# A change to a kernel

A Trainium2 kernel in Tile for eight cores. Each change is traced through the code before it is run; then its result is given, and at the end why.

## The inputs

From the reference program:

~~~python
kernel_name = 'mk_seq_preln_d1_jaxref_r4_85e362'
_drawn_inputs = setup_float32
def setup_float32(seed: int=0):
    np.random.seed(seed)
    _w = jnp.asarray
    def _L0_attn_setup():
        import jax, jax.numpy as jnp
        import numpy as np
        B, S, D, H = (2, 512, 256, 16)
        HD = D // H
        key = jax.random.key(0)
        ks = jax.random.split(key, 5)
        return {'x': jax.random.normal(ks[0], (B, S, D), dtype=jnp.float32), 'qkv_w': jax.random.normal(ks[1], (3 * D, D), dtype=jnp.float32) * (1.0 / np.sqrt(D)), 'qkv_b': jax.random.normal(ks[2], (3 * D,), dtype=jnp.float32) * 0.02, 'proj_w': jax.random.normal(ks[3], (D, D), dtype=jnp.float32) * (1.0 / np.sqrt(D)), 'proj_b': jax.random.normal(ks[4], (D,), dtype=jnp.float32) * 0.02}
    _L0_attn_in = _L0_attn_setup()
    def _L0_ffn_setup():
        import jax, jax.numpy as jnp
        import numpy as np
        FP8_MAX = 448.0
        key = jax.random.key(0)
        k_x, k_w, k_b = jax.random.split(key, 3)
        B, S, IN, OUT = (4, 2048, 256, 256)
        x = jax.random.normal(k_x, (B, S, IN), dtype=jnp.float32)
        w_fp32 = jax.random.normal(k_w, (OUT, IN), dtype=jnp.float32)
        weight_fp8 = w_fp32.astype(jnp.float8_e4m3fn).astype(jnp.float32)
        bias = jax.random.normal(k_b, (OUT,), dtype=jnp.float32)
        input_scale = jnp.ones((1,), dtype=jnp.float32)
        weight_scale = jnp.ones((1,), dtype=jnp.float32)
        return {'x': x, 'weight_fp8': weight_fp8, 'bias': bias, 'input_scale': input_scale, 'weight_scale': weight_scale}
    _L0_ffn_in = _L0_ffn_setup()
    _d = {'L0_attn_x': _L0_attn_in['x'], 'L0_attn_qkv_w': _L0_attn_in['qkv_w'], 'L0_attn_qkv_b': _L0_attn_in['qkv_b'], 'L0_attn_proj_w': _L0_attn_in['proj_w'], 'L0_attn_proj_b': _L0_attn_in['proj_b'], 'L0_ffn_weight_fp8': _L0_ffn_in['weight_fp8'], 'L0_ffn_bias': _L0_ffn_in['bias'], 'L0_ffn_input_scale': _L0_ffn_in['input_scale'], 'L0_ffn_weight_scale': _L0_ffn_in['weight_scale']}
    _x0 = _d['L0_attn_x']
    _d['L0_attn_x'] = jax.random.normal(jax.random.fold_in(jax.random.key(0), 1), (16, 512, 256), dtype=_x0.dtype)
    del _x0
    return _d
def setup_float32(seed=0):
    import zlib
    import numpy as np
    out = dict(_drawn_inputs(seed))
    spreads = {}
    factors = {}
    for name, (base, spread) in spreads.items():
        noise = np.random.default_rng([zlib.crc32(name.encode()), seed]).standard_normal(out[name].shape)
        drawn = base * np.exp(spread * noise) if base else spread * noise
        out[name] = jnp.asarray(drawn.astype(out[name].dtype))
    for name, factor in factors.items():
        out[name] = (out[name] * factor).astype(out[name].dtype)
    return out
def setup_inputs():
    return {k: jnp.asarray(v).astype(jnp.bfloat16) for k, v in setup_float32(0).items()}
~~~

## The kernel

This version passes the check below.

~~~python
from contextlib import ExitStack
import numpy as np
import concourse.bass as bass
from concourse import mybir
from concourse.masks import make_identity
F32 = mybir.dt.float32
I32 = mybir.dt.int32
BF16 = mybir.dt.bfloat16
ALU = mybir.AluOpType
ACTF = mybir.ActivationFunctionType
P = 128
S = 512
D = 256
H = 16
NB = 2
NT = S // P
GROUPS = [list(range(8))]
CHUNKS = [(0, 0, 2), (0, 2, 2), (1, 0, 2), (1, 2, 1), (1, 3, 1)]
WHOLE, TILES, HALVES = [(0, P, 0, 2 * D)], [(0, P, 0, D), (0, P, D, 2 * D)], [(0, P // 2, 0, D), (P // 2, P, 0, D)]
PARTS = [WHOLE, WHOLE, TILES, [(0, P, 0, D)], HALVES]
DOWN = 2.0**-20
LO, HI, FINITE = 1e-37, 1e30, 1e37
def input_shard_spec():
    return {"L0_attn_x": (("core_a", "core_b", "hbm"), None, None)}
def kernel(tc, ins, outs):
    nc = tc.nc
    eng = mybir.EngineType
    with ExitStack() as es:
        const = es.enter_context(tc.sbuf_pool(name="const", bufs=1))
        every = [const.tile([P, 8, nq * D], BF16, name=f"every{c}") for c, (_, _, nq) in enumerate(CHUNKS)]
        heard = const.tile([2, 8, 4], BF16, name="heard")
        pools = {"work": 2, "small": 4, "ptp": 8}
        pools = [es.enter_context(tc.sbuf_pool(name=n, bufs=k)) for n, k in pools.items()]
        pools += [es.enter_context(tc.psum_pool(name=n, bufs=k)) for n, k in (("psS", 3), ("psO", 1), ("psM", 1))]
        def collective():
            return tc.collective(
                replica_groups=GROUPS, shared_outs=[e[:] for e in [*every, heard]], sems=sum(len(p) for p in PARTS) + 1
            )
        with collective() as cc:
            with tc.manual_schedule(engines={eng.PE, eng.Activation, eng.DVE, eng.Pool}):
                verdict, again = body(tc, nc, const, pools, ins, outs[0], every, heard, cc)
        safe = nc.values_load(verdict(), min_val=0, max_val=1)
        with tc.If(safe < 1):
            with collective() as cc:
                again(cc)
def body(tc, nc, const, pools, ins, out, every, heard, cc):
    work, small, ptp, psS, psO, psM = pools
    x_d = ins["L0_attn_x"]
    bt = const.tile([6, P], BF16, name="bt")
    zeros = const.tile([P, S], BF16, name="zeros")
    nc.gpsimd.memset(zeros[:, 0:2], 0.0)
    nc.vector.memset(zeros[:], 0.0)
    x_sb = [const.tile([P, NT, D], BF16, name=f"x{b}") for b in range(NB)]
    wqkv = const.tile([P, 6, D], BF16, name="wqkv")
    wp = const.tile([P, 2, D], BF16, name="wp")
    wf = const.tile([P, 2, D], BF16, name="wf")
    w_d = ins["L0_attn_qkv_w"].rearrange("(c p) d -> p c d", p=P)
    xr = [x_d[b].rearrange("(p t) d -> p t d", p=P) for b in range(NB)]
    qb = ins["L0_attn_qkv_b"]
    nc.sync.dma_start(out=x_sb[0][:, 0:2, :], in_=xr[0][:, 0:2, :])
    nc.scalar.dma_start(out=wqkv[:, 0:4:2, :], in_=w_d[:, 0:4:2, :])
    nc.sync.dma_start(out=x_sb[0][:, 2:4, :], in_=xr[0][:, 2:4, :])
    nc.scalar.dma_start(out=wqkv[:, 1:4:2, :], in_=w_d[:, 1:4:2, :])
    nc.sync.dma_start(out=wqkv[:, 4:6, :], in_=w_d[:, 4:6, :])
    nc.sync.dma_start(out=bt[:], in_=qb.rearrange("(k p) -> k p", p=P))
    nc.sync.dma_start(out=wp[:], in_=ins["L0_attn_proj_w"].rearrange("(c p) d -> p c d", p=P))
    nc.sync.dma_start(out=wf[:], in_=ins["L0_ffn_weight_fp8"].rearrange("(c p) d -> p c d", p=P))
    pb_row = const.tile([1, 2, D], BF16, name="pb_row")
    nc.sync.dma_start(out=pb_row[:, 0, :], in_=ins["L0_attn_proj_b"].rearrange("(o d) -> o d", o=1))
    nc.sync.dma_start(out=pb_row[:, 1, :], in_=ins["L0_ffn_bias"].rearrange("(o d) -> o d", o=1))
    sc_in = const.tile([P, 2], BF16, name="sc_in")
    for i, n in enumerate(("L0_ffn_input_scale", "L0_ffn_weight_scale")):
        nc.sync.dma_start(out=sc_in[:, i : i + 1], in_=ins[n].rearrange("(o d) -> o d", o=1).to_broadcast([P, 1]))
    nc.sync.dma_start(out=x_sb[1][:], in_=xr[1])
    ident = const.tile([P, P], BF16, name="ident")
    make_identity(nc, ident[:])
    mask = const.tile([P, 2], F32, name="mask")
    iota = const.tile([P, 1], I32, name="iota")
    nc.gpsimd.iota(iota[:], pattern=[[0, 1]], base=0, channel_multiplier=1)
    nhalf = const.tile([P, 8], F32, name="nhalf")
    nc.gpsimd.memset(nhalf[:], -0.5)
    ones = const.tile([P, P], BF16, name="ones")
    nc.gpsimd.memset(ones[:], 1.0)
    vaug = [const.tile([P, NT, H, 32], BF16, name=f"vaug{b}") for b in range(NB)]
    wqkT = const.tile([P, 2, 2, D], BF16, name="wqkT")
    wvT = const.tile([P, 2, D], BF16, name="wvT")
    wpT = const.tile([P, 2, D], BF16, name="wpT")
    wfT = const.tile([P, 2, D], BF16, name="wfT")
    qT = [const.tile([P, 4, S], BF16, name=f"qT{b}") for b in range(NB)]
    kT = [const.tile([P, 2, S], BF16, name=f"kT{b}") for b in range(NB)]
    xn = [const.tile([P, NT, D], BF16, name=f"xn{b}") for b in range(NB)]
    xnT = [const.tile([P, 2, S], BF16, name=f"xnT{b}") for b in range(NB)]
    xb = [const.tile([P, NT, D], F32, name=f"xb{b}") for b in range(NB)]
    A = [const.tile([P, NT, D], BF16, name=f"A{b}") for b in range(NB)]
    R = const.tile([P, NB, NT, 4, 4], F32, name="R")
    MV = const.tile([P, NB, NT, 2], F32, name="MV")
    bqk = const.tile([P, 6], F32, name="bqk")
    bqm = const.tile([P, 2, 2], F32, name="bqm")
    bv = const.tile([P, 2], BF16, name="bv")
    bias_bc = const.tile([P, 2, D], F32, name="bias_bc")
    cs = const.tile([P, 1], F32, name="cs")
    cs_abs = const.tile([P, 1], F32, name="cs_abs")
    cs_neg = const.tile([P, 1], F32, name="cs_neg")
    is2 = const.tile([P, 2], F32, name="is2")
    def ps(pool, tag, shape, dt=F32):
        return pool.tile(shape, dt, name=tag, tag=tag)
    def norm_stats(srcs, mv):
        sts = [small.tile([P, 6], F32, name="st") for _ in srcs]
        for st, s in zip(sts, srcs):
            nc.vector.bn_stats(out=st[:], in_=s)
        for i, st in enumerate(sts):
            nc.vector.bn_aggr(out=mv[:, i, :], in_=st[:])
    def rstd(mv, rs, n, e=nc.gpsimd):
        e.tensor_scalar(out=rs, in0=mv[:, :, 1], scalar1=1.0, scalar2=1e-5, op0=ALU.mult, op1=ALU.add)
        nc.gpsimd.tensor_tensor(out=rs, in0=rs, in1=nhalf[:, :n], op=ALU.pow)
    mv0 = [const.tile([P, 2, 2], F32, name=f"mv0_{i}") for i in range(4)]
    rs0 = [const.tile([P, 2], F32, name=f"rs0_{i}") for i in range(4)]
    def ln_stats(b, hf, e=nc.gpsimd):
        i = 2 * b + hf
        norm_stats([x_sb[b][:, 2 * hf + u, :] for u in range(2)], mv0[i])
        rstd(mv0[i], rs0[i][:], 2, e)
    def ln_norm(b, hf):
        i = 2 * b + hf
        for u in range(2):
            nc.vector.tensor_scalar(
                out=xn[b][:, 2 * hf + u, :], in0=x_sb[b][:, 2 * hf + u, :], scalar1=mv0[i][:, u, 0:1],
                scalar2=rs0[i][:, u : u + 1], op0=ALU.subtract, op1=ALU.mult,
            )
    def ln_norm_pool(b, hf):
        i = 2 * b + hf
        nm = const.tile([P, 2], F32, name=f"nm{i}")
        nc.gpsimd.tensor_tensor(out=nm[:], in0=mv0[i][:, :, 0], in1=rs0[i][:], op=ALU.mult)
        nc.gpsimd.tensor_scalar(out=nm[:], in0=nm[:], scalar1=-1.0, scalar2=0.0, op0=ALU.mult, op1=ALU.add)
        for u in range(2):
            nc.gpsimd.tensor_scalar(
                out=xn[b][:, 2 * hf + u, :], in0=x_sb[b][:, 2 * hf + u, :], scalar1=rs0[i][:, u : u + 1],
                scalar2=nm[:, u : u + 1], op0=ALU.mult, op1=ALU.add,
            )
    def ln_T(b, ts, pool, tag):
        pt = ps(pool, tag, [P, 2, len(ts) * P], BF16)
        for u, t in enumerate(ts):
            for k in range(2):
                nc.tensor.transpose(pt[:, k, u * P : (u + 1) * P], xn[b][:, t, k * P : (k + 1) * P], ident[:])
        nc.vector.tensor_copy(xnT[b][:, :, ts[0] * P : (ts[-1] + 1) * P], pt[:])
    def proj_mm(dst, b, w, G, c0, n):
        for k in range(2):
            nc.tensor.matmul(
                dst, lhsT=wqkT[:, k, w, G * P : (G + 1) * P], rhs=xnT[b][:, k, c0 : c0 + n], start=(k == 0),
                stop=(k == 1), skip_group_check=True,
            )
    def q_evac(pq, b, G, par, c0, n):
        nc.vector.tensor_scalar(
            out=qT[b][:, 2 * G + par, c0 : c0 + n], in0=pq, scalar1=mask[:, par : par + 1],
            scalar2=bqm[:, G, par : par + 1], op0=ALU.mult, op1=ALU.add,
        )
    def kproj(b, G, c0, n):
        pk = ps(psM, "m", [P, n])
        proj_mm(pk[:], b, 1, G, c0, n)
        nc.vector.tensor_scalar_add(kT[b][:, G, c0 : c0 + n], pk[:], bqk[:, 2 + G : 3 + G])
    def qproj(b, G, hf):
        pq = ps(psM, "m", [P, D])
        proj_mm(pq[:], b, 0, G, hf * D, D)
        for par in range(2):
            q_evac(pq[:], b, G, par, hf * D, D)
    def vproj(b, hf):
        vproj_evac(b, hf, vproj_mm(b, hf, psM, "m"))
    def vproj_mm(b, hf, pool, tag):
        pv = ps(pool, tag, [P, 2, D])
        for u in range(2):
            for k in range(2):
                t = 2 * hf + u
                nc.tensor.matmul(
                    pv[:, u, :], lhsT=xnT[b][:, k, t * P : (t + 1) * P], rhs=wvT[:, k, :], start=(k == 0),
                    stop=(k == 1), skip_group_check=True,
                )
        return pv
    def vproj_evac(b, hf, pv):
        nc.vector.tensor_copy(
            vaug[b][:, 2 * hf : 2 * hf + 2, :, 0:16], pv[:].rearrange("p t (h i) -> p t h i", i=16)
        )
    def w_T(pt, w, cs_):
        for k in range(2):
            for i, c in enumerate(cs_):
                nc.tensor.transpose(pt[:, k, i, :], w[:, c, k * P : (k + 1) * P], ident[:])
    def wpf_T():
        pt = ps(psM, "m", [P, 2, 2, 2, P], BF16)
        w_T(pt[:, 0], wp, (0, 1))
        w_T(pt[:, 1], wf, (0, 1))
        for i, wT in enumerate((wpT, wfT)):
            nc.vector.tensor_copy(wT[:].rearrange("p k e -> p (k e)"), pt[:, i].rearrange("p k c e -> p (k c e)"))
    rows = const.tile([1, 2, D], BF16, name="rows")
    rhi = const.tile([1, D], F32, name="rhi")
    def bias_rows():
        pv = ps(psM, "m", [1, D])
        for k in range(2):
            nc.tensor.matmul(pv[:], lhsT=bv[:, k : k + 1], rhs=wpT[:, k, :], start=(k == 0), stop=(k == 1))
        nc.vector.tensor_add(rhi[:], pv[:], pb_row[:, 0, :])
        nc.vector.tensor_copy(rows[:, 0, :], rhi[:])
        nc.vector.tensor_sub(rows[:, 1, :], rhi[:], rows[:, 0, :])
    def scales():
        sin32 = const.tile([P, 1], F32, name="sin32")
        nc.vector.tensor_copy(sin32[:], sc_in[:, 0:1])
        nc.vector.tensor_mul(cs[:], sc_in[:, 0:1], sc_in[:, 1:2])
        isneg = const.tile([P, 1], F32, name="isneg")
        nc.vector.tensor_scalar(out=isneg[:], in0=sin32[:], scalar1=0.0, scalar2=-2.0, op0=ALU.is_lt, op1=ALU.mult)
        nc.vector.tensor_scalar_add(isneg[:], isneg[:], 1.0)
        nc.vector.tensor_mul(cs_abs[:], cs[:], isneg[:])
        nc.vector.tensor_scalar_mul(cs_neg[:], cs_abs[:], -1 / DOWN)
        nc.vector.tensor_mul(is2[:, 0:1], sin32[:], sin32[:])
        nc.vector.tensor_scalar_mul(is2[:, 1:2], is2[:, 0:1], 1e-5)
    def bias_all():
        pb = ps(psM, "m", [P, 2, D])
        for i, (lo, hi) in enumerate(((rows[:, 0, :], rows[:, 1, :]), (pb_row[:, 1, :], None))):
            nc.tensor.matmul(pb[:, i, :], lhsT=ones[0:1, :], rhs=lo, start=True, stop=hi is None, skip_group_check=True)
            if hi is not None:
                nc.tensor.matmul(pb[:, i, :], lhsT=ones[0:1, :], rhs=hi, start=False, stop=True, skip_group_check=True)
        nc.vector.tensor_copy(bias_bc[:], pb[:])
        add_bias(0)
    def add_bias(b):
        nc.gpsimd.tensor_tensor(
            out=xb[b][:], in0=x_sb[b][:], in1=bias_bc[:, 0:1, :].to_broadcast([P, NT, D]), op=ALU.add
        )
    rounds = []
    for c, (b, q0, nq) in enumerate(CHUNKS):
        kn = 4 // nq
        for g in range(4):
            for k0 in range(0, NT, kn):
                rounds.append((c, b, q0, nq, g, list(range(k0, k0 + kn))))
    NR = len(rounds)
    s_tiles, p_tiles = {}, {}
    o_tile = [None]
    def scores(r):
        c, b, q0, nq, g, kts = rounds[r]
        ts = [ps(psS, "s", [P, 2, len(kts), nq * P]) for _ in range(2)]
        s_tiles[r] = ts
        for ki, kt in enumerate(kts):
            for j in range(4):
                nc.tensor.matmul(
                    ts[j // 2][:, j % 2, ki, :], lhsT=kT[b][32 * j : 32 * j + 32, g // 2, kt * P : (kt + 1) * P],
                    rhs=qT[b][32 * j : 32 * j + 32, g, q0 * P : (q0 + nq) * P], start=True, stop=True,
                    skip_group_check=True,
                )
    def exps(r):
        p_tiles[r] = []
        for t in s_tiles.pop(r):
            pT = ptp.tile(list(t.shape), BF16, name="pT", tag="pT")
            nc.scalar.activation(pT[:], t[:], ACTF.Exp, scale=0.25)
            p_tiles[r].append(pT)
    def add_zeros(cols):
        o = o_tile[0][:].rearrange("p a g b c -> p (a g b c)")[:, 0 : 2 * P]
        for _ in range(0, cols, 2 * P):
            nc.tensor.matmul(
                o, lhsT=zeros[:, 0:P], rhs=zeros[:, 0 : 2 * P], start=False, stop=False, skip_group_check=True
            )
    after_R = []
    def pv(r, warm_cols=0, js=range(4), meanwhile=None):
        c, b, q0, nq, g, kts = rounds[r]
        ng = 2 if nq == 1 else 1
        if kts[0] == 0 and g % ng == 0 and js[0] == 0:
            o = ps(*((psM, "m") if r == NR - 2 else (psO, "o")), [P, nq, ng, 4, 32])
            o_tile[0] = o
            nc.tensor.matmul(
                o[:].rearrange("p a g b c -> p (a g b c)"), lhsT=zeros[:, 0:P], rhs=zeros[:, 0 : nq * ng * P],
                start=True, stop=False, skip_group_check=True,
            )
        o = o_tile[0]
        add_zeros(warm_cols)
        pts = p_tiles[r]
        for j in js:
            for ki, kt in enumerate(kts):
                for q in range(nq):
                    nc.tensor.matmul(
                        o[:, q, g % ng, j, :], lhsT=pts[j // 2][:, j % 2, ki, q * P : (q + 1) * P],
                        rhs=vaug[b][:, kt, 8 * (g // 2) + 2 * j + g % 2, :], start=False, stop=(kt == NT - 1),
                        skip_group_check=True,
                    )
        if kts[-1] != NT - 1 or g % ng != ng - 1 or js[-1] != 3:
            return
        if ng == 1:
            rr = R[:, b, q0 : q0 + nq, g, :]
            nc.vector.reciprocal(rr, o[:, :, 0, :, 16])
            nc.vector.tensor_tensor(
                out=A[b][:, q0 : q0 + nq, P * (g // 2) : P * (g // 2) + P].rearrange(
                    "p t (j s i) -> p t j s i", s=2, i=16
                )[:, :, :, g % 2, :],
                in0=o[:, :, 0, :, 0:16], in1=rr.unsqueeze(3).to_broadcast([P, nq, 4, 16]), op=ALU.mult,
            )
        else:
            G = g // 2
            rr = R[:, b, q0, 2 * G : 2 * G + 2, :]
            nc.vector.reciprocal(rr, o[:, 0, :, :, 16])
            while after_R:
                after_R.pop()()
            if meanwhile:
                meanwhile()
            nc.vector.tensor_tensor(
                out=A[b][:, q0, P * G : P * G + P].rearrange("p (j s i) -> p s j i", s=2, i=16),
                in0=o[:, 0, :, :, 0:16], in1=rr.unsqueeze(3).to_broadcast([P, 2, 4, 16]), op=ALU.mult,
            )
    def send(cc, c, res, parts=None):
        b, q0, nq = CHUNKS[c]
        dst = out.rearrange("(r b) (p t) d -> b p r t d", b=NB, p=P)[b][:, :, q0 : q0 + nq, :]
        dst = dst.rearrange("p r t d -> p r (t d)")
        first = sum(len(p) for p in PARTS[:c])
        parts = range(len(PARTS[c])) if parts is None else parts
        for i in parts:
            p0, p1, c0, c1 = PARTS[c][i]
            sem = cc.sems[first + i]
            inc = cc.remote_dma_broadcast_einops(
                every[c][p0:p1, :, c0:c1], res[p0:p1, c0:c1], remote_sem=sem, repeat="R p f -> S p R f"
            )
            cc.wait_inc(sem, inc, acquire=[every[c][p0:p1, :, c0:c1]])
        for i in parts:
            p0, p1, c0, c1 = PARTS[c][i]
            nc.sync.dma_start(out=dst[p0:p1, :, c0:c1], in_=every[c][p0:p1, :, c0:c1])
    results = [const.tile([P, nq * D], BF16, name=f"res{c}") for c, (_, _, nq) in enumerate(CHUNKS)]
    flags = const.tile([P, 4], BF16, name="flags")
    nc.gpsimd.memset(flags[:], 1.0)
    def in_range(e, b):
        r = R[:, b].rearrange("p t g j -> p (t g j)")
        lo, hi = (const.tile([P, 64], F32, name=f"{n}{b}") for n in ("lo", "hi"))
        e.tensor_scalar(out=lo[:], in0=r, scalar1=LO, scalar2=1.0, op0=ALU.is_ge, op1=ALU.mult)
        e.tensor_scalar(out=hi[:], in0=r, scalar1=HI, scalar2=1.0, op0=ALU.is_le, op1=ALU.mult)
        e.tensor_tensor(out=lo[:], in0=lo[:], in1=hi[:], op=ALU.mult)
        return lambda: nc.vector.tensor_reduce(
            out=flags[:, b : b + 1], in_=lo[:], axis=mybir.AxisListType.X, op=ALU.min
        )
    def finite(b, n, flag):
        ok = const.tile([P, n], F32, name=f"ok{b}")
        nc.gpsimd.tensor_scalar(
            out=ok[:], in0=MV[:, b, 0:n, 1], scalar1=FINITE, scalar2=1.0, op0=ALU.is_le, op1=ALU.mult
        )
        for t in range(1, n):
            nc.gpsimd.tensor_tensor(out=ok[:, 0:1], in0=ok[:, 0:1], in1=ok[:, t : t + 1], op=ALU.mult)
        nc.gpsimd.tensor_copy(flag, ok[:, 0:1])
    def tell():
        sums = ps(psM, "m", [2, 4])
        nc.tensor.matmul(sums[:], lhsT=ones[:, 0:2], rhs=flags[:], start=True, stop=True)
        told = const.tile([2, 4], BF16, name="told")
        nc.scalar.copy(told[:], sums[:])
        inc = cc.remote_dma_broadcast_einops(heard[:], told[:], remote_sem=cc.sems[-1], repeat="R p f -> S p R f")
        cc.wait_inc(cc.sems[-1], inc, acquire=[heard[:]])
    def verdict():
        least = const.tile([1, 1], F32, name="least")
        nc.vector.tensor_reduce(out=least[:], in_=heard[0:1], axis=mybir.AxisListType.XY, op=ALU.min)
        safe = const.tile([1, 1], I32, name="safe")
        nc.vector.tensor_scalar(out=safe[:], in0=least[:], scalar1=P - 0.5, scalar2=None, op0=ALU.is_ge)
        return safe[:]
    def again(cc):
        for b in range(NB):
            with tc.For_i(0, NT, 1) as t:
                qt = work.tile([P, 4, P], BF16, name="qt")
                at = work.tile([P, D], BF16, name="at")
                nc.vector.tensor_copy(qt[:], qT[b][:, :, bass.ds(t * P, P)])
                for h in range(H):
                    G, i, par = h // 8, h % 8 // 2, h % 2
                    sc = ps(psS, "s", [P, S])
                    rows32 = slice(32 * i, 32 * i + 32)
                    nc.tensor.matmul(
                        sc[:], lhsT=qt[rows32, 2 * G + par, :], rhs=kT[b][rows32, G, :],
                        start=True, stop=True,
                    )
                    top = small.tile([P, 1], F32, name="top")
                    nc.vector.tensor_reduce(out=top[:], in_=sc[:], axis=mybir.AxisListType.X, op=ALU.max)
                    nc.vector.tensor_scalar_mul(top[:], top[:], -0.25)
                    pr = ptp.tile([P, S], BF16, name="pT", tag="pT")
                    nc.scalar.activation(pr[:], sc[:], ACTF.Exp, bias=top[:], scale=0.25)
                    pt = ps(psM, "m", [P, NT, P], BF16)
                    for k in range(NT):
                        nc.tensor.transpose(pt[:, k, :], pr[:, k * P : (k + 1) * P], ident[:])
                    pT = ptp.tile([P, NT, P], BF16, name="pT", tag="pT")
                    nc.vector.tensor_copy(pT[:], pt[:])
                    o = ps(psO, "o", [P, 32])
                    for k in range(NT):
                        nc.tensor.matmul(
                            o[:], lhsT=pT[:, k, :], rhs=vaug[b][:, k, h, :], start=(k == 0), stop=(k == NT - 1)
                        )
                    rr = small.tile([P, 1], F32, name="rr")
                    nc.vector.reciprocal(rr[:], o[:, 16:17])
                    nc.vector.tensor_scalar_mul(at[:, 16 * h : 16 * h + 16], o[:, 0:16], rr[:])
                nc.vector.tensor_copy(A[b][:, bass.ds(t, 1), :], at[:].unsqueeze(1))
        for c in range(len(CHUNKS)):
            for step, _ in post(c, cc, main=False):
                step()
    def post(c, cc=cc, main=True):
        b, q0, nq = CHUNKS[c]
        n = nq * P
        aT = work.tile([P, 2, n], BF16, name=f"aT{nq}")
        x1 = work.tile([P, nq, D], F32, name=f"x1{nq}")
        x1b = work.tile([P, nq, D], F32, name=f"x1b{nq}")
        y = work.tile([P, nq, D], F32, name=f"y{nq}")
        cc_ = work.tile([P, nq, D], F32, name=f"c{nq}")
        xq = work.tile([P, nq, D], BF16, name=f"xq{nq}")
        xqT = work.tile([P, 2, n], BF16, name=f"xqT{nq}")
        res = results[c]
        apart = main and PARTS[c] is TILES
        us = [slice(u, u + 1) for u in range(nq)] if apart else [slice(0, nq)]
        down = nq == 1 and main
        if down:
            ys = const.tile([P, nq, D], F32, name="ys")
            xqTs = [const.tile([P, n], BF16, name=f"xqTs{k}") for k in range(2)]
        def transposes(src, t0):
            pt = ps(psM, "m", [P, 2, n], BF16)
            for u in range(nq):
                for k in range(2):
                    nc.tensor.transpose(pt[:, k, u * P : (u + 1) * P], src[:, t0 + u, k * P : (k + 1) * P], ident[:])
            return pt
        def linear(lT, wT):
            pp = ps(psM, "m", [P, nq, D])
            for u in range(nq):
                for k in range(2):
                    nc.tensor.matmul(
                        pp[:, u, :], lhsT=lT[:, k, u * P : (u + 1) * P], rhs=wT[:, k, :], start=(k == 0),
                        stop=(k == 1), skip_group_check=True,
                    )
            return pp
        def s1():
            pt = transposes(A[b], q0)
            nc.vector.tensor_copy(aT[:], pt[:])
        mv = MV[:, b, q0 : q0 + nq, :]
        rs = small.tile([P, nq], F32, name=f"rs{nq}")
        def s2():
            pp = linear(aT, wpT)
            nc.vector.tensor_add(x1[:], pp[:], xb[b][:, q0 : q0 + nq, :])
        def s2b():
            if apart:
                sts = [small.tile([P, 6], F32, name="st") for _ in range(nq)]
                for u in range(nq):
                    nc.vector.bn_stats(out=sts[u][:], in_=x1[:, u, :])
                nc.vector.bn_aggr(out=mv[:, 0, :], in_=sts[0][:])
                after_R.append(lambda: s2c(sts[1]))
            else:
                norm_stats([x1[:, u, :] for u in range(nq)], mv)
                s2c()
        def s2c(st=None):
            if st is not None:
                nc.vector.bn_aggr(out=mv[:, 1, :], in_=st[:])
            nc.gpsimd.tensor_scalar(
                out=rs[:], in0=mv[:, :, 1], scalar1=is2[:, 0:1], scalar2=is2[:, 1:2], op0=ALU.mult, op1=ALU.add
            )
            nc.gpsimd.tensor_tensor(out=rs[:], in0=rs[:], in1=nhalf[:, :nq], op=ALU.pow)
        def s3():
            for u in range(nq):
                nc.vector.tensor_scalar(
                    out=y[:, u, :], in0=x1[:, u, :], scalar1=mv[:, u, 0:1], scalar2=rs[:, u : u + 1],
                    op0=ALU.subtract, op1=ALU.mult,
                )
        def s3b():
            for u in us:
                nc.vector.tensor_scalar(
                    out=cc_[:, u].bitcast(I32), in0=y[:, u].bitcast(I32), scalar1=0x7F800000, scalar2=0x00400000,
                    op0=ALU.bitwise_and, op1=ALU.bitwise_or,
                )
            if down:
                nc.vector.tensor_scalar_mul(ys[:], y[:], DOWN)
        def s3c():
            for u in [] if down else us[::-1]:
                nc.vector.tensor_scalar(
                    out=cc_[:, u], in0=cc_[:, u], scalar1=1.5 * 2.0**-6, scalar2=2.0**20, op0=ALU.max, op1=ALU.mult
                )
        def s4():
            if down:
                for out, in1, op in ((y, ys, ALU.add), (xq, y, ALU.subtract)):
                    nc.vector.scalar_tensor_tensor(
                        out=out[:], in0=cc_[:], scalar=1.5 * 2.0**-6, in1=in1[:], op0=ALU.max, op1=op
                    )
                return
            for u in range(nq):
                e = nc.gpsimd if u == 1 else nc.vector
                e.tensor_tensor(out=y[:, u, :], in0=y[:, u, :], in1=cc_[:, u, :], op=ALU.add)
                if not apart:
                    s4x(u)
        def s4x(u):
            e = nc.gpsimd if u == 1 else nc.vector
            e.tensor_tensor(out=xq[:, u, :], in0=y[:, u, :], in1=cc_[:, u, :], op=ALU.subtract)
        def s4x_all():
            for u in range(nq):
                s4x(u)
        def s4b():
            nc.gpsimd.tensor_tensor(
                out=x1b[:], in0=x1[:], in1=bias_bc[:, 1:2, :].to_broadcast([P, nq, D]), op=ALU.add
            )
        def s5():
            pt = transposes(xq, 0)
            top = 448.0 * DOWN if down else 448.0
            def clip(out, k):
                nc.vector.tensor_scalar(out=out, in0=pt[:, k], scalar1=top, scalar2=-top, op0=ALU.min, op1=ALU.max)
            if not down:
                return clip(xqT[:], slice(0, 2))
            clip(xqTs[0][:], 0)
            return lambda: clip(xqTs[1][:], 1)
        def s6_idle():
            pp = ps(psO, "o", [P, D])
            for k in range(2):
                nc.tensor.matmul(pp[:], lhsT=xqTs[k][:], rhs=wfT[:, k, :], start=(k == 0), stop=(k == 1))
            scaled = const.tile([P, D], F32, name="scaled")
            nc.scalar.activation(scaled[:], pp[:], ACTF.Copy, scale=cs_neg[:])
            nc.gpsimd.tensor_tensor(out=res[:], in0=scaled[:], in1=x1b[:, 0, :], op=ALU.add)
            send(cc, c, res)
        def s6_tile(u):
            pp = ps(psS, "s", [P, D]) if u else ps(psM, "m", [P, D])
            for k in range(2):
                nc.tensor.matmul(
                    pp[:], lhsT=xqT[:, k, u * P : (u + 1) * P], rhs=wfT[:, k, :], start=(k == 0), stop=(k == 1)
                )
            nc.vector.scalar_tensor_tensor(
                out=res[:, u * D : (u + 1) * D], in0=pp[:], scalar=cs_abs[:], in1=x1b[:, u, :], op0=ALU.mult, op1=ALU.add
            )
            send(cc, c, res, [u])
        def s6():
            if nq == 1 and main:
                return s6_idle()
            pp = linear(xqT, wfT)
            nc.vector.scalar_tensor_tensor(
                out=res[:].rearrange("p (t d) -> p t d", t=nq), in0=pp[:], scalar=cs_abs[:], in1=x1b[:],
                op0=ALU.mult, op1=ALU.add,
            )
            send(cc, c, res)
        last = [(s6, 4 * n)]
        if apart:
            last = [(lambda: s6_tile(0), 2 * n), (lambda: s6_tile(1), 2 * n)]
        return [(s1, 2 * n), (s2, 4 * n), (s2b, 0), (s3, 0), (s3b, 0), (s3c, 0), (s4, 0), *([(s4x_all, 0)] if apart else []), (s4b, 0), (s5, 2 * n), *last]
    def post_last(c, hook_T, hook_mm):
        b, q0, nq = CHUNKS[c]
        aT = work.tile([P, 2, P], BF16, name="aTl")
        x1 = const.tile([P, D], F32, name="x1l")
        x1b = const.tile([P, D], F32, name="x1bl")
        y = const.tile([P, D], F32, name="yl")
        xm = const.tile([P, D], F32, name="xml")
        ys = const.tile([P, D], F32, name="ysl")
        seen = const.tile([1, 1], F32, name="seen")
        c1 = const.tile([P, D], F32, name="cl")
        xq = const.tile([P, D], BF16, name="xql")
        xqT = const.tile([P, 2, P], BF16, name="xqTl")
        res = results[c]
        mv = MV[:, b, q0 : q0 + 1, :]
        sd = small.tile([P, 1], F32, name="sdl")
        pp = ps(psS, "s", [P, D])
        def residual():
            nc.tensor.matmul(pp[:], lhsT=ident[:], rhs=x_sb[b][:, q0, :], start=True, stop=False, skip_group_check=True)
            for i in range(2):
                nc.tensor.matmul(
                    pp[:], lhsT=ones[0:1, :], rhs=rows[:, i, :], start=False, stop=False, skip_group_check=True
                )
        def half_T(k):
            pt = ps(psS, "s", [P, P], BF16)
            nc.tensor.transpose(pt[:], A[b][:, q0, k * P : (k + 1) * P], ident[:])
            return lambda: (nc.scalar.copy if k else nc.vector.tensor_copy)(aT[:, k, :], pt[:])
        def half_mm(k):
            nc.tensor.matmul(
                pp[:], lhsT=aT[:, k, :], rhs=wpT[:, k, :], start=False, stop=(k == 1), skip_group_check=True
            )
        def center(meanwhile):
            nc.vector.tensor_scalar(
                out=xm[:], in0=pp[:], scalar1=mv[:, 0, 0:1], scalar2=DOWN, op0=ALU.subtract, op1=ALU.mult
            )
            nc.vector.reciprocal(sd[:], sd[:])
            meanwhile()
            nc.scalar.activation(ys[:, P:D], xm[:, P:D], ACTF.Copy, scale=sd[:])
        def add_ffn_bias():
            nc.scalar.copy(x1[:], pp[:])
            nc.gpsimd.tensor_tensor(out=x1b[:], in0=x1[:], in1=bias_bc[:, 1, :], op=ALU.add)
        def rest():
            st = small.tile([P, 6], F32, name="st")
            nc.vector.bn_stats(out=st[:], in_=pp[:])
            second = hook_T()
            nc.vector.bn_aggr(out=mv[:, 0, :], in_=st[:])
            second()
            nc.scalar.activation(sd[:], mv[:, 0, 1:2], ACTF.Sqrt, bias=is2[:, 1:2], scale=is2[:, 0:1])
            finite(b, 4, flags[:, 3:4])
            hook_mm(center)
            add_ffn_bias()
            warm(6, psM, "m")
            nc.vector.tensor_scalar(out=y[:], in0=xm[:], scalar1=sd[:], scalar2=1 / DOWN, op0=ALU.mult, op1=ALU.mult)
            nc.vector.tensor_scalar_mul(ys[:, 0:P], xm[:, 0:P], sd[:])
            hs = [slice(0, P), slice(P, D)]
            for h in hs:
                nc.vector.tensor_scalar(
                    out=c1[:, h].bitcast(I32), in0=y[:, h].bitcast(I32), scalar1=0x7F800000, scalar2=0x00400000,
                    op0=ALU.bitwise_and, op1=ALU.bitwise_or,
                )
            for h in hs:
                nc.vector.scalar_tensor_tensor(
                    out=y[:, h], in0=c1[:, h], scalar=1.5 * 2.0**-6, in1=ys[:, h], op0=ALU.max, op1=ALU.add
                )
            for h in hs:
                nc.vector.scalar_tensor_tensor(
                    out=xq[:, h], in0=c1[:, h], scalar=1.5 * 2.0**-6, in1=y[:, h], op0=ALU.max, op1=ALU.subtract
                )
            last_flag[0]()
            for k, h in enumerate(hs):
                pt = ps(psS, "s", [P, P], BF16) if k == 0 else ps(psM, "m", [P, P], BF16)
                nc.tensor.transpose(pt[:], xq[:, h], ident[:])
                nc.vector.tensor_scalar(
                    out=xqT[:, k, :], in0=pt[:], scalar1=448.0 * DOWN, scalar2=-448.0 * DOWN, op0=ALU.min,
                    op1=ALU.max,
                )
            nc.vector.tensor_copy(seen[:], x1b[0:1, 0:1])
            pf = ps(psS, "s", [P, D])
            for k in range(2):
                nc.tensor.matmul(
                    pf[:], lhsT=xqT[:, k, :], rhs=wfT[:, k, :], start=(k == 0), stop=(k == 1), skip_group_check=True
                )
            tell()
            nc.vector.scalar_tensor_tensor(
                out=res[:, 0:D], in0=pf[:], scalar=cs_neg[:], in1=x1b[:], op0=ALU.mult, op1=ALU.add
            )
            send(cc, c, res)
        return residual, half_T, half_mm, rest
    def warm(n, pool=psO, tag="o"):
        w = ps(pool, tag, [P, S])
        for _ in range(n):
            nc.tensor.matmul(w[:], lhsT=zeros[:, 0:P], rhs=zeros[:], start=True, stop=True, skip_group_check=True)
    nc.vector.tensor_scalar(
        out=iota[:], in0=iota[:], scalar1=4, scalar2=1, op0=ALU.logical_shift_right, op1=ALU.bitwise_and
    )
    nc.vector.tensor_copy(mask[:, 1:2], iota[:])
    nc.vector.tensor_scalar(out=mask[:, 0:1], in0=mask[:, 1:2], scalar1=-1.0, scalar2=1.0, op0=ALU.mult, op1=ALU.add)
    warm(3)
    for G in range(2):
        pt = ps(psS, "s", [P, 2, 2, P], BF16)
        w_T(pt, wqkv, (G, 2 + G))
        nc.scalar.copy(wqkT[:, :, :, G * P : (G + 1) * P], pt[:])
    ln_stats(0, 0, e=nc.vector)
    ln_stats(0, 1)
    ln_norm(0, 0)
    for b in range(NB):
        nc.gpsimd.memset(vaug[b][:], 1.0)
    warm(1)
    ln_T(0, (0, 1), psM, "m")
    pbt = ps(psO, "o", [P, 6], BF16)
    nc.tensor.transpose(pbt[:], bt[:], ident[0:6, 0:6])
    nc.scalar.copy(bqk[:], pbt[:])
    nc.scalar.copy(bv[:], pbt[:, 4:6])
    for par in range(2):
        nc.scalar.activation(bqm[:, :, par], pbt[:, 0:2], ACTF.Copy, scale=mask[:, par : par + 1])
    pt = ps(psS, "s", [P, 2, 2, P], BF16)
    w_T(pt, wqkv, (4, 5))
    nc.scalar.copy(wvT[:].rearrange("p k e -> p (k e)"), pt[:].rearrange("p k c e -> p (k c e)"))
    ln_norm(0, 1)
    pk = ps(psS, "s", [P, S])
    pq = ps(psS, "s", [P, S])
    proj_mm(pq[:, 0:D], 0, 0, 0, 0, D)
    proj_mm(pk[:, 0:D], 0, 1, 0, 0, D)
    nc.scalar.activation(kT[0][:, 0, 0:D], pk[:, 0:D], ACTF.Identity, bias=bqk[:, 2:3])
    q_evac(pq[:, 0:D], 0, 0, 0, 0, D)
    ln_T(0, (2, 3), psM, "m")
    scores(0)
    q_evac(pq[:, 0:D], 0, 0, 1, 0, D)
    def f(fn, *args):
        return lambda: fn(*args)
    F = {r: [] for r in range(NR + 1)}
    T = {r: [] for r in range(NR + 1)}
    def add(lst, r, cols, fn, *args):
        lst[r].append((f(fn, *args), cols))
    def place(c, spots):
        for (lst, r), item in zip(spots, post(c)):
            lst[r].append(item)
    pre = {0: [f(kproj, 0, 0, D, D), lambda: vproj_evac(0, 0, vproj_mm(0, 0, psO, "o"))]}
    add(F, 0, 1024, kproj, 0, 1, 0, S)
    add(T, 0, 512, warm, 1)
    add(F, 1, 1024, vproj, 0, 1)
    add(F, 2, 512, qproj, 0, 1, 0)
    add(F, 3, 512, qproj, 0, 0, 1)
    add(F, 4, 512, qproj, 0, 1, 1)
    add(F, 5, 1024, wpf_T)
    add(F, 6, 512, bias_rows)
    add(F, 7, 768, bias_all)
    add(T, 7, 0, scales)
    add(T, 3, 0, ln_stats, 1, 0)
    add(T, 4, 0, ln_norm_pool, 1, 0)
    add(T, 5, 0, ln_stats, 1, 1)
    add(T, 6, 0, ln_norm_pool, 1, 1)
    add(T, 8, 1024, ln_T, 1, (0, 1, 2, 3), psM, "m")
    place(0, [(F, 9), (F, 10), (T, 10), (T, 12), (T, 13), (T, 13), (T, 14), (T, 14), (F, 16), (T, 17)])
    add(F, 11, 1024, kproj, 1, 0, 0, S)
    add(F, 12, 512, qproj, 1, 0, 0)
    add(F, 13, 1024, vproj, 1, 0)
    add(F, 14, 1024, vproj, 1, 1)
    add(F, 15, 1024, kproj, 1, 1, 0, S)
    place(1, [(F, 17), (F, 19), (T, 19), (T, 20), (T, 20), (T, 20), (T, 21), (T, 21), (F, 23), (T, 23)])
    add(T, 17, 0, add_bias, 1)
    add(F, 18, 512, qproj, 1, 1, 0)
    add(F, 20, 512, qproj, 1, 0, 1)
    add(F, 21, 512, qproj, 1, 1, 1)
    place(2, [(F, 25), (T, 25), (T, 25), (T, 26), (T, 26), (F, 28), (F, 29), (F, 29), (T, 26), (T, 29), (F, 30), (T, 30)])
    place(3, [(T, 28), (F, 29), (T, 29), (T, 30), (T, 30), (T, 32), (T, 32), (T, 30), (F, 32), (F, 32)])
    add(F, 29, 0, add_zeros, 768)
    def transpose_3():
        second = F[NR][0][0]()
        warm(1)
        return second
    def product_3(center):
        center(F[NR][1][0])
    last_flag = []
    def start_last():
        F[NR + 1] = post_last(len(CHUNKS) - 1, transpose_3, product_3)
    add(T, 17, 0, lambda: in_range(nc.vector, 0)())
    add(T, 24, 0, finite, 0, 4, flags[:, 2:3])
    add(T, 31, 0, start_last)
    for r in range(NR):
        exps(r)
        for fn in pre.get(r, []):
            fn()
        warm_cols = 1024 - sum(n for _, n in F[r] + T[r]) if 3 <= r < 28 else 0
        if r >= 28 and r != 30:
            pv(r - 1, warm_cols)
        if r + 1 < NR:
            scores(r + 1)
        for fn, _ in F[r]:
            fn()
        if 0 < r < 28 or r == 30:
            pv(r - 1, warm_cols)
        for fn, _ in T[r]:
            fn()
    residual, half_T, half_mm, rest = F[NR + 1]
    root = const.tile([P, 1], F32, name="root")
    nc.scalar.activation(root[:], is2[:, 0:1], ACTF.Sqrt)
    pv(NR - 1, js=range(0, 2))
    pv(NR - 1, js=range(2, 4), meanwhile=lambda: half_T(0)())
    residual()
    half_mm(0)
    last_flag.append(in_range(nc.gpsimd, 1))
    half_T(1)()
    warm(2)
    for fn, _ in T[NR]:
        fn()
    half_mm(1)
    rest()
    return verdict, again
~~~

## The check

Each version is built for the chip and then run in the instruction-level simulator with its race detector on. The run must end, and the outputs must be finite and agree with the reference within bounds. A version can fail by a data race, a semaphore race, a deadlock, NaN or inf, wrong values, a read of memory that it has not written, or a refusal by the build. The simulator fills memory that was never written with NaN and refuses most reads of bytes that still belong to an earlier tile. Tile gives a tile its slot at its first write; tiles of one tag take their slots in the order in which the code first writes them, while other ready work may be reordered; a deadlock over slots is found when the kernel is built.

## Change 1, to the kernel above

~~~diff
--- before.py
+++ after.py
@@ -680,7 +680,7 @@
     add(F, 15, 1024, kproj, 1, 1, 0, S)
     place(1, [(F, 17), (F, 19), (T, 19), (T, 20), (T, 20), (T, 20), (T, 21), (T, 21), (F, 23), (T, 23)])
     add(T, 17, 0, add_bias, 1)
-    add(F, 18, 512, qproj, 1, 1, 0)
+    add(T, 16, 512, qproj, 1, 1, 0)
     add(F, 20, 512, qproj, 1, 0, 1)
     add(F, 21, 512, qproj, 1, 1, 1)
     place(2, [(F, 25), (T, 25), (T, 25), (T, 26), (T, 26), (F, 28), (F, 29), (F, 29), (T, 26), (T, 29), (F, 30), (T, 30)])
~~~

### Trace

1. The single hunk removes `add(F, 18, 512, qproj, 1, 1, 0)` and adds `add(T, 16, 512, qproj, 1, 1, 0)`. It touches one `psM` tile of tag "m" ([128, 256] F32), `xnT[1]` columns 0:256, `wqkT[:, k, 0, 128:256]`, `bqm`, `mask` and `qT[1][:, 2:4, 0:256]`. Through `warm_cols` it also alters the zero matmuls of rounds 16 and 18. No semaphore, shape or pool changes.

2. Round numbers. Chunks 0, 1 and 2 have nq=2, so kn=2 and 8 rounds each: 0-7, 8-15, 16-23. Chunks 3 and 4 have nq=1, so 4 rounds each: 24-27, 28-31. NR=32. Keys 16 and 18 exist in `T` and `F`.

3. Are the operands of the moved projection written by T[16]? `add(T, 8, 1024, ln_T, 1, (0, 1, 2, 3), ...)` writes all of `xnT[1]` in iteration 8. `wqkT` G=1 is copied before round 0 by the `for G in range(2)` loop. `bqm` and `mask` are also set before round 0. `qproj, 1, 0, 0` already reads the same `xnT[1]` columns in F[12]. All producers stand earlier, so this closes.

4. Does any reader meet `qT[1]` slices 2 and 3 too early, or lose bytes to the earlier write? `scores(r + 1)` runs in iteration r before F[r]. Round 20 is chunk 2, g=2, so its scores come in iteration 19 and read `qT[1][32j.., 2, 0:256]`. The old place was iteration 18; the new one is 16, two iterations earlier still. Scores 16 to 19 read slices 0 and 1 only. Slices 2 and 3 of columns 0:256 have no other writer, the other G=1 call being `qproj, 1, 1, 1` on 256:512 in F[21]. Nothing older is overwritten.

5. Can the one-slot tag "m" lock? Iteration 16 runs `exps(16)`, `scores(17)`, then F[16], which is the ninth item of `place(0, ...)`. Chunk 0 is WHOLE, so its list has ten items and the ninth is s5: transposes into "m", then a DVE clip. Next comes `pv(15, warm_cols)`, whose tile, opened by `pv(14)`, is `psO` since 14 is not NR-2. Then T[16]: `pq` waits for the s5 clip, which stands earlier on DVE and depends only on the PE transposes before it.

6. The next user of "m" is s1 of chunk 1 in F[17]. It waits for both `q_evac` calls, which stand on DVE after the normalisation of pv(15). That normalisation needs PE matmuls of round 15, issued before `proj_mm`, and `exps(15)`, done an iteration earlier on ScalarE. Every wait points backwards in the issue order. Between T[16] and F[17], iteration 17 issues `exps(17)` and `scores(18)`; neither uses "m". Then F[17] s1, `pv(16)` and T[17], with s6 of chunk 0 taking "m" after s1. In iteration 18 "m" now has no user, which cannot block anything.

7. Warm columns. Round 16: F[16] gives 2n = 512 and T[16] gives 512, so `warm_cols` is 0 and `range(0, 0, 256)` issues nothing. Round 18: F[18] and T[18] are now empty, so it is 1024 and `add_zeros` issues four matmuls in `pv(17)`. Round 17 is chunk 2, g=0, kts [2, 3]; the tile was opened by `pv(16)` with a `start=True` zero matmul over all 256 columns. The four add zero with `start=False` over `[:, 0:2*P]`, exactly that tile. By the Trainium skill's PSUM page, a matmul without the first flag adds where the bit is set, so the sums are unchanged.

8. Bank conflict? `psS` takes three two-bank tiles, `psO` one bank, `psM` one: eight banks, unchanged. `pq` is 1 KiB in its own bank, and PE writes it before DVE reads it under the tile dependency. The two `q_evac` calls read one PSUM input each and write SBUF bf16, as other `qproj` calls do.

9. Weighing. The riskiest new access is `pq` taking the single "m" slot between s5 of chunk 0 and s1 of chunk 1; step 6 shows all its waits pointing to earlier instructions. The values are identical, with the projection ready three iterations before `scores(20)`. The forecast is that the version passes.

Verdict before the run: it passes the check (chance of passing: 96 in 100).

### Result

The version passed the check.

## Why change 1 passed

A near version read memory that it had not written, or went out of bounds:

~~~text
concourse.bass_interp.WorkerFailure: Worker process crashed during simulation: 1 (exit code 1), 2 (exit code 1), 3 (exit code 1), 4 (exit code 1), 5 (exit code 1), 6 (exit code 1), 7 (exit code 1), 8 (exit code 1)
Worker 1 raised RuntimeError: Attempt to read data for sbuf tensor qT1_169 (id: 33) accessed memory that's uninitialized
(The other workers' errors are in this exception's `raised`, and on stderr.)
~~~

From that version to this one:

~~~diff
--- before.py
+++ after.py
@@ -681,5 +681,5 @@
     place(1, [(F, 17), (F, 19), (T, 19), (T, 20), (T, 20), (T, 20), (T, 21), (T, 21), (F, 23), (T, 23)])
     add(T, 17, 0, add_bias, 1)
-    add(F, 19, 512, qproj, 1, 1, 0)
+    add(T, 16, 512, qproj, 1, 1, 0)
     add(F, 20, 512, qproj, 1, 0, 1)
     add(F, 21, 512, qproj, 1, 1, 1)
~~~

Loop order decides this, and it stands in the code: in each iteration `scores(r + 1)` is issued before `F[r]` and `T[r]`. Round 20 is chunk 2 with g=2, so in iteration 19 `scores(20)` is the first reader of `qT[1]` slice 2, columns 0:256. `qproj, 1, 1, 0` is the only writer of slices 2 and 3 there. In the lists `F` and `T` it must therefore be issued by the end of iteration 18; `add(T, 16, 512, qproj, 1, 1, 0)` comes at the end of iteration 16 and leaves two whole iterations, 17 and 18, in between.

The near version had `add(F, 19, 512, qproj, 1, 1, 0)`, which iteration 19 issues after `scores(20)`. Its message names `qT1_169` as uninitialized; the reading instruction is not named, but `scores(20)` is the only reader of those bytes that the code issues ahead of `F[19]`.

The early edge also holds: `ln_T` for batch 1 fills `xnT[1]` in `T[8]`, and `wqkT`, `bqm` and `mask` are set before round 0. In `psM`, which has one slot, `pq` falls between s5 of chunk 0 (`F[16]`) and s1 of chunk 1 (`F[17]`), and each wait points to earlier instructions.

The warm matmuls shift from 512 columns to 0 in round 16 and from 512 to 1024 in round 18. The four of round 18 add products of `zeros` into the tile that `pv(16)` opened, so values stay.

On a chip. No chip run of this version is shown, and a pass in the simulator leaves that open.

The trace in hindsight. The forecast was right. Step 4 decided it: it placed the first read, `scores(20)`, in iteration 19, ahead of `F[19]`, which is the boundary that the near version crossed. Steps 5 and 6 closed the one-slot "m" tag, and the pass settles that no slot deadlock was found in the build. Step 7's counts hold: 0 columns in round 16, and 1024 in round 18, four matmuls of 256. No step rested on left-out lines.

To carry over. When a producer is moved within a hand-ordered round schedule, find the iteration that issues its first reader and the place inside that iteration: here `scores(r + 1)` comes before `F[r]`, so a producer in `F` or `T` that `scores(20)` reads must be issued by the end of iteration 18. Check too that its inputs exist by the new place and that a one-slot tag still has only backward waits.
